# A change to a kernel

A Trainium2 kernel in raw Bass. Each change is traced through the code before it is run; then its result is given, and at the end why.

## The inputs

From the reference program:

~~~python
kernel_name = 'mk_xattn_ffn_d1_seqx_r8_990b0e'
~~~

The reference program's inputs, by name, type and shape:

~~~text
x: float32 [4, 256, 256]
ctx_1024: float32 [4, 256, 128]
L0_xattn_Wq: float32 [128, 128]
L0_xattn_bq: float32 [128]
L0_xattn_Wk: float32 [128, 128]
L0_xattn_bk: float32 [128]
L0_ffn_router_gate: float32 [8, 256]
L0_ffn_expert_gate_up: float32 [8, 256, 256]
L0_ffn_expert_down: float32 [8, 128, 256]
~~~

## The kernel

This version passes the check below. Parts that the changes do not touch are left out, as marked.

~~~python
import concourse.bass as bass
from concourse import mybir
from contextlib import ExitStack
def cross_attention_moe_kernel(
    nc: bass.Bass,
    x: bass.AP,
    ctx_feats: bass.AP,
    Wq: bass.AP,
    bq: bass.AP,
    Wk: bass.AP,
    bk: bass.AP,
    router_gate: bass.AP,
    gate_up: bass.AP,
    down: bass.AP,
    out: bass.AP,
):
# ... lines 17 to 21 left out
    P = 128
    B, L, N = x.shape
    D = Wq.shape[0]
    E = router_gate.shape[0]
    I = down.shape[1]
    EPS = 1e-5
    PAIRS = B // 2
    LT = L // P
    NT = N // P
    TP = 2 * LT
    TOK = 2 * L
# ... lines 33 to 40 stand in the diff
        def sb(name, shape, dt=f32):
            return ctx.enter_context(nc.sbuf_tensor(name, shape, dt))
        def sem(name):
            return ctx.enter_context(nc.semaphore(name))
        x_sb = sb("x_sb", [P, B * LT, N])
        x1_sb = sb("x1_sb", [P, B * LT, N])
        out_sb = sb("out_sb", [P, B * LT, N])
        ctx_sb = sb("ctx_sb", [P, B * NT, D])
        wqk_sb = sb("wqk_sb", [P, 2, D])
        bias_sb = sb("bias_sb", [P, 2])
        gate_sb = sb("gate_sb", [E, N])
        gu_raw = sb("gu_raw", [P, E, NT, 2 * I])
        down_raw = sb("down_raw", [P, E, N])
        gu_hi = sb("gu_hi", [P, E, NT, 2, I], f32r)
# ... lines 55 to 60 stand in the diff
        expert_id = sb("expert_id", [P, TP, E])
        wqkT = sb("wqkT", [P, 2, P])
        gateT = sb("gateT", [P, NT, 2, E], f32r)
        ctxT = sb("ctxT", [P, 2 * N])
        qT = sb("qT", [P, 2 * N])
        kT = sb("kT", [P, 2 * N])
        stats = sb("stats", [P, TP, 6])
        mean_var = sb("mean_var", [P, TP, 2])
        var_eps = sb("var_eps", [P, TP])
        rstd = sb("rstd", [P, TP])
        ln = sb("ln", [P, TP, N])
        lnT = sb("lnT", [P, 2, NT, L])
        neg_max = sb("neg_max", [P, TP])
        probs = sb("probs", [P, TP, N])
        denom = sb("denom", [P, TP])
        rdenom = sb("rdenom", [P, TP])
        probsT = sb("probsT", [P, 2, NT, N])
        stats2 = sb("stats2", [P, TP, 6])
        mean_var2 = sb("mean_var2", [P, TP, 2])
        var_eps2 = sb("var_eps2", [P, TP])
        rstd2 = sb("rstd2", [P, TP])
        hs = sb("hs", [P, TP, N])
        hsT_hi = sb("hsT_hi", [P, PAIRS, NT, TOK], f32r)
        hsT_lo = sb("hsT_lo", [P, PAIRS, NT, TOK], f32r)
        logits_lo = sb("logits_lo", [P, TP, E])
        logits = sb("logits", [P, TP, E])
# ... lines 87 to 97 left out
        scoresT = sb("scoresT", [E, TOK])
        score_row = sb("score_row", [1, PAIRS, E, TOK])
# ... lines 100 to 103 left out
        h = sb("h", [P, 2, TOK])
        h_hi = sb("h_hi", [P, 2, TOK], f32r)
        h_lo = sb("h_lo", [P, 2, TOK], f32r)
        def bank(name, shape):
            return ctx.enter_context(nc.psum_tensor(name, shape, f32))
        ps_g = [bank(f"ps_g{i}", [P, TOK]) for i in range(2)]
# ... lines 110 to 119 stand in the diff
        att_filled = sem("att_filled")
        act_drained = sem("act_drained")
        dve_drained = sem("dve_drained")
# ... lines 123 to 132 stand in the diff
        scores_ready = sem("scores_ready")
        row_ready = sem("row_ready")
        gu_hi_ready = sem("gu_hi_ready")
        gu_lo_ready = sem("gu_lo_ready")
        down_hi_ready = sem("down_hi_ready")
        down_lo_ready = sem("down_lo_ready")
        gu_filled = sem("gu_filled")
        tanh_ready = sem("tanh_ready")
        bc_ready = sem("bc_ready")
        scaled_ready = sem("scaled_ready")
        gated_ready = sem("gated_ready")
        h_ready = sem("h_ready")
        h_hi_ready = sem("h_hi_ready")
        h_lo_ready = sem("h_lo_ready")
        down_done = sem("down_done")
        out_ps0_ready = sem("out_ps0_ready")
# ... lines 149 to 164 stand in the diff
            return BANKS[BANK[p, name]]
# ... lines 166 to 180 stand in the diff
        @block.sync
        def _(sp):
            def load_gu(i):
                es = slice(i * EL, (i + 1) * EL)
                sp.dma_start(gu_raw[:, es], gate_up[es].rearrange("e (k q) f -> q e k f", q=P)).then_inc(gu_in[i], 16)
# ... lines 186 to 199 stand in the diff
            for b in range(B):
                sp.wait_ge(out_ready, b + 1)
                sp.dma_start(out[b].rearrange("(t q) n -> q t n", q=P),
                             out_sb[:, b * LT:(b + 1) * LT, :]).then_inc(stored[b], 16)
            for b in range(B):
                sp.wait_ge(stored[b], 16)
        @block.gpsimd
        def _(pool):
            nc.gpsimd.memset(ident[:], 0.0).then_inc(consts, 1)
            nc.gpsimd.memset(minus_half[:], -0.5).then_inc(consts, 1)
            pool.wait_ge(consts, 1)
# ... lines 211 to 223 stand in the diff
                                        ALU.subtract).then_inc(gu_lo_ready, 1)
            def down_lo_part(e):
                pool.wait_ge(down_hi_ready, e + 1)
                nc.gpsimd.tensor_tensor(down_lo[:, e], down_raw[:, e], down_hi[:, e].bitcast(f32),
                                        ALU.subtract).then_inc(down_lo_ready, 1)
            def broadcast(U):
                p, e = divmod(U, E)
                if e == 0:
                    pool.wait_ge(row_ready, 16 * (p + 1))
# ... lines 233 to 255 stand in the diff
                nc.gpsimd.tensor_tensor(h_lo[:, U % 2], h[:, U % 2], h_hi[:, U % 2].bitcast(f32),
                                        ALU.subtract).then_inc(h_lo_ready, 1)
                if U + 1 < E:
                    down_lo_part(U + 1)
                if U + 4 < E:
                    gu_lo_part(U + 4)
        @block.tensor
        def _(pe):
# ... lines 264 to 280 stand in the diff
                elif name[:2] in ("LT", "AT"):
# ... lines 282 to 291 stand in the diff
                            last = nc.tensor.transpose(v[:, c, t * P:(t + 1) * P],
                                                       src[:, bi * LT + t, c * P:(c + 1) * P], ident[:])
                elif name[0] == "M":
                    bi = int(name[1])
                    wait_drained(pe, p, f"LT{bi}")
                    wait_drained(pe, p, f"AT{bi}")
                    for t in range(LT):
                        for c in range(NT):
                            last = nc.tensor.matmul(dst[:, t * N:(t + 1) * N], lnT[:, bi, c, t * P:(t + 1) * P],
# ... lines 301 to 353 stand in the diff
                    pe.wait_ge(hi_ready, 2 * (p + 1))
                if p == 0:
# ... lines 356 to 363 stand in the diff
                            wait_drained(pe, p, "H1")
                        last = nc.tensor.matmul(dst[:], w[:, e, c, half], a[:, p, c],
# ... lines 366 to 380 stand in the diff
                    cols = slice(j * P, (j + 1) * P)
                    dst = ps_out[j // 2][:, (j % 2) * N:(j % 2 + 1) * N]
                    terms = ((h_lo, down_hi), (h_hi, down_lo), (h_hi, down_hi))
                    for i, (a, w) in enumerate(terms):
                        last = nc.tensor.matmul(dst, a[:, U % 2, cols], w[:, e],
                                                start=(e == 0 and i == 0 and j % 2 == 0),
                                                stop=(e == E - 1 and i == 2), skip_group_check=True)
                    if j == TP - 1:
                        last.then_inc(down_done, 1)
                    elif e == E - 1 and j % 2 == 1:
                        last.then_inc(out_ps0_ready, 1)
            for U in range(UNITS + 2):
# ... lines 393 to 435 stand in the diff
                                             bias=neg_max[:, j:j + 1],
                                             accum_out=denom[:, j:j + 1]).then_inc(exp_ready, 1)
                    act.wait_ge(exp_ready, 4 * p + 2 * bi + 2)
                    act.sem_inc(act_drained, 1)
                elif name in ("H0", "H1"):
                    bi = int(name[1])
                    act.wait_ge(att_filled, filled(p, name))
                    v = bank_of(p, name)[:].rearrange("q (k r) -> q k r", k=NT)
                    nc.scalar.copy(hsT_hi[:, p, :, bi * L:(bi + 1) * L], v).then_inc(hi_ready, 1)
                elif name == "logits":
                    act.wait_ge(gap_ready, p + 1)
                    nc.scalar.activation(e_gap[:], gap[:], ACT.Exp).then_inc(egap_ready, 1)
                elif name == "scoresT":
                    act.wait_ge(att_filled, filled(p, name))
# ... lines 450 to 479 stand in the diff
                    act.wait_ge(down_done, U - 1)
                nc.scalar.copy(h_hi[:, U % 2], h[:, U % 2]).then_inc(h_hi_ready, 1)
        @block.vector
        def _(dve):
            steps = [0]
            def step(ins):
                ins.then_inc(dve_step, 1)
                steps[0] += 1
                dve.wait_ge(dve_step, steps[0])
            def mean_and_var(src, tiles, st, mv, ve):
                for i, j in enumerate(tiles):
                    ins = nc.vector.bn_stats(st[:, j], src(j))
                    ins.then_inc(dve_step, 1)
                    steps[0] += 1
                dve.wait_ge(dve_step, steps[0])
                for j in tiles:
                    ins = nc.vector.bn_aggr(mv[:, j], st[:, j])
                    ins.then_inc(dve_step, 1)
                    steps[0] += 1
# ... lines 499 to 528 stand in the diff
                    step(nc.vector.reciprocal(rdenom[:, 2 * bi:2 * bi + 2], denom[:, 2 * bi:2 * bi + 2]))
# ... lines 530 to 536 stand in the diff
                    dve.wait_ge(att_filled, filled(p, name))
                    ins = nc.vector.tensor_tensor(x1_sb[:, t0:t0 + LT].rearrange("q t n -> q (t n)"),
                                                  bank_of(p, name)[:],
                                                  x_sb[:, t0:t0 + LT].rearrange("q t n -> q (t n)"), ALU.add)
                    ins.then_inc(dve_drained, 1)
                    dve.wait_ge(dve_drained, drain_count(p, name))
                    mean_and_var(x1t, [bi * LT, bi * LT + 1], stats2, mean_var2, var_eps2)
                elif name in ("H0", "H1"):
                    bi = int(name[1])
                    dve.wait_ge(hi_ready, 2 * p + bi + 1)
                    v = bank_of(p, name)[:].rearrange("q (k r) -> q k r", k=NT)
                    cols = slice(bi * L, (bi + 1) * L)
                    nc.vector.tensor_tensor(hsT_lo[:, p, :, cols], v, hsT_hi[:, p, :, cols].bitcast(f32),
                                            ALU.subtract).then_inc(dve_drained, 1)
# ... lines 551 to 558 stand in the diff
                step(nc.vector.tensor_copy(logits_lo[:], parts[:, :, 1]))
                nc.vector.tensor_tensor(logits[:], parts[:, :, 0], logits_lo[:], ALU.add).then_inc(dve_drained, 1)
                dve.wait_ge(dve_drained, drain_count(p, "logits"))
                for j in range(TP):
                    ins = nc.vector.max(top[:, j], logits[:, j])
                    ins.then_inc(dve_step, 1)
# ... lines 565 to 570 stand in the diff
                    steps[0] += 1
                dve.wait_ge(dve_step, steps[0])
                step(nc.vector.tensor_copy(top_id[:], top_no[:, :, 0:2]))
                for r in range(2):
                    ins = nc.vector.tensor_tensor(is_top[:, r], expert_id[:],
                                                  top_id[:, :, r:r + 1].broadcast_to([P, TP, E]), ALU.is_equal)
                    ins.then_inc(dve_step, 1)
                    steps[0] += 1
                dve.wait_ge(egap_ready, p + 1)
                step(nc.vector.tensor_scalar(one_e[:], e_gap[:], 1.0, 2.0, ALU.add, ALU.mult))
                step(nc.vector.reciprocal(w_top[:, :, 0], one_e[:]))
                step(nc.vector.tensor_tensor(w_top[:, :, 1], w_top[:, :, 0], e_gap[:], ALU.mult))
                for r in range(2):
                    ins = nc.vector.tensor_tensor(w_is_top[:, r], is_top[:, r],
                                                  w_top[:, :, r:r + 1].broadcast_to([P, TP, E]), ALU.mult)
                    ins.then_inc(dve_step, 1)
# ... lines 587 to 616 stand in the diff
            norm_x1(0, 1)
            att(0, "H0")
# ... lines 619 to 632 stand in the diff
                if i == 0:
                    dve.wait_ge(out_ps0_ready, p + 1)
                else:
                    dve.wait_ge(down_done, (p + 1) * E)
                nc.vector.tensor_tensor(out_sb[:, t0:t0 + LT], ps_out[i][:].rearrange("q (t n) -> q t n", t=LT), x1_sb[:, t0:t0 + LT],
                                        ALU.add).then_inc(out_ready, 1)
            for U in range(UNITS):
                dve.wait_ge(tanh_ready, U + 1)
                dve.wait_ge(bc_ready, U + 1)
                nc.vector.scalar_tensor_tensor(out=scaled[:], in0=tanh_g[:, U % 2], scalar=1.0, in1=score_bc[:, U % 2],
                                               op0=ALU.add, op1=ALU.mult).then_inc(scaled_ready, 1)
                dve.wait_ge(scaled_ready, U + 1)
                nc.vector.tensor_tensor(gated[:], ps_g[U % 2][:], scaled[:], ALU.mult).then_inc(gated_ready, 1)
                dve.wait_ge(gated_ready, U + 1)
                dve.wait_ge(gu_filled, 2 * U + 2)
                if U >= 2:
                    dve.wait_ge(h_lo_ready, U - 1)
# ... lines 650 to 657 stand in the diff
                    norm_x1(1, 0)
                    norm_x1(1, 1)
# ... lines 660 to 666 stand in the diff
                    finish(0, 1)
            finish(1, 0)
            finish(1, 1)
_INS = ['x', 'ctx_1024', 'L0_xattn_Wq', 'L0_xattn_bq', 'L0_xattn_Wk', 'L0_xattn_bk',
        'L0_ffn_router_gate', 'L0_ffn_expert_gate_up', 'L0_ffn_expert_down']
_OUTS = [((4, 256, 256), 'float32')]
def kernel(**inputs):
# ... lines 674 to 683 left out
    for i, (shape, dtype) in enumerate(_OUTS):
# ... lines 685 to 690 left out
~~~

## The check

Each version is built for the chip and then run in the instruction-level simulator with its race detector on. The run must end, and the outputs must be finite and agree with the reference within bounds. A version can fail by a data race, a semaphore race, a deadlock, NaN or inf, wrong values, a read of memory that it has not written, or a refusal by the build. The simulator fills memory that was never written with NaN and refuses most reads of bytes that still belong to an earlier tile.

## Change 1, to the kernel above

~~~diff
--- before.py
+++ after.py
@@ -33,8 +33,6 @@
     UNITS = PAIRS * E
     GU_LOADS = 4
     WARM_UP = 8
-    ROUTED_FROM = 4
-    ROUTER = TP * NT * 2
     EL = E // GU_LOADS
     ctx = ExitStack()
     with ctx:
@@ -55,6 +53,7 @@
         gu_lo = sb("gu_lo", [P, E, NT, 2, I], f32r)
         down_hi = sb("down_hi", [P, E, N], f32r)
         down_lo = sb("down_lo", [P, E, N], f32r)
+        warm = sb("warm", [P, P])
         ident = sb("ident", [P, P])
         minus_half = sb("minus_half", [P, TP])
         expert_no = sb("expert_no", [P, TP, E], mybir.dt.int32)
@@ -110,10 +109,13 @@
         ps_u = [bank(f"ps_u{i}", [P, TOK]) for i in range(2)]
         ps_out = [bank(f"ps_out{i}", [P, 2 * N]) for i in range(2)]
         ps_a = [bank(f"ps_a{i}", [P, TOK]) for i in range(2)]
-        x_in = [sem(f"x_in{p}") for p in range(PAIRS)]
+        x_in = [sem(f"x_in{b}") for b in range(3)]
         ctx_in = [sem(f"ctx_in{p}") for p in range(PAIRS)]
-        wqk_in = sem("wqk_in")
-        small_in = sem("small_in")
+        wq_in = sem("wq_in")
+        wk_in = sem("wk_in")
+        warm_ready = sem("warm_ready")
+        bias_in = sem("bias_in")
+        gate_in = sem("gate_in")
         gu_in = [sem(f"gu_in{i}") for i in range(GU_LOADS)]
         down_in = [sem(f"down_in{i}") for i in range(2)]
         consts = sem("consts")
@@ -123,10 +125,12 @@
         dve_step = sem("dve_step")
         var_ready = sem("var_ready")
         rstd_ready = sem("rstd_ready")
-        ln_ready = sem("ln_ready")
+        ln_ready = [sem(f"ln_ready{p}") for p in range(PAIRS)]
+        hs_ready = sem("hs_ready")
         max_ready = sem("max_ready")
         exp_ready = sem("exp_ready")
-        probs_ready = sem("probs_ready")
+        rdenom_ready = sem("rdenom_ready")
+        probs_ready = [sem(f"probs_ready{p}") for p in range(PAIRS)]
         hi_ready = sem("hi_ready")
         gap_ready = sem("gap_ready")
         egap_ready = sem("egap_ready")
@@ -149,16 +153,15 @@
         out_ready = sem("out_ready")
         stored = [sem(f"stored{b}") for b in range(B)]
         BANKS = [ps_out[0], ps_g[0], ps_u[0], ps_g[1], ps_u[1], ps_out[1], ps_a[0], ps_a[1]]
-        READER = {"wqkT": "dve", "gateT": "dve", "ctxT": "act", "q": "act", "k": "act", "E0": "act", "E1": "act",
-                  "LT0": "dve", "LT1": "dve", "AT0": "act", "AT1": "act", "M0": "dve", "M1": "dve",
-                  "H0": "dve", "H1": "dve", "logits": "dve", "scoresT": "act"}
-        FILLS = [(0, "ctxT"), (0, "wqkT"), (0, "q"), (0, "k"), (0, "gateT"), (0, "E0"), (0, "E1"), (0, "LT0"),
-                 (0, "LT1"), (0, "AT0"), (0, "AT1"), (0, "M0"), (0, "M1"), (1, "ctxT"), (1, "q"), (1, "k"),
-                 (0, "H0"), (0, "H1"), (1, "E0"), (1, "E1"), (0, "logits"), (0, "scoresT"), (1, "LT0"), (1, "LT1"),
-                 (1, "AT0"), (1, "AT1"), (1, "M0"), (1, "M1"), (1, "H0"), (1, "H1"), (1, "logits"), (1, "scoresT")]
+        FILLS = [(0, "ctxT0"), (0, "wq"), (0, "ctxT1"), (0, "wk"), (0, "q0"), (0, "k0"), (0, "q1"), (0, "k1"),
+                 (0, "gateT"), (0, "E0"), (0, "E1"), (0, "LT0"), (0, "AT0"), (0, "LT1"), (0, "AT1"), (0, "M0"),
+                 (0, "M1"), (1, "ctxT"), (1, "q"), (1, "k"), (1, "LT0"), (0, "H0"), (0, "H1"), (1, "LT1"),
+                 (1, "E0"), (1, "E1"), (0, "logits"), (1, "AT0"), (1, "AT1"), (0, "scoresT"), (1, "M0"), (1, "M1"),
+                 (1, "H0"), (1, "H1"), (1, "logits"), (1, "scoresT")]
+        DVE_READS = ("wq", "wk", "k0", "gateT", "M0", "M1", "H0", "H1", "logits")
         BANK = {}
         for use in FILLS:
-            in_six = use[0] == 0 and use[1] not in ("wqkT", "gateT", "logits", "scoresT")
+            in_six = use[0] == 0 and use[1] not in ("wq", "wk", "gateT")
             turn = sum((b < 6) == in_six for b in BANK.values())
             BANK[use] = turn % 6 if in_six else 6 + turn % 2
         def bank_of(p, name):
@@ -166,15 +169,19 @@
         def filled(p, name):
             return FILLS.index((p, name)) + 1
         def drain_count(p, name):
-            return sum(READER[n] == READER[name] for _, n in FILLS[:filled(p, name)])
+            return sum((n in DVE_READS) == (name in DVE_READS) for _, n in FILLS[:filled(p, name)])
         def wait_drained(eng, p, name):
-            eng.wait_ge(act_drained if READER[name] == "act" else dve_drained, drain_count(p, name))
+            eng.wait_ge(dve_drained if name in DVE_READS else act_drained, drain_count(p, name))
         def wait_bank_free(eng, p, name):
             before = [u for u in FILLS[:filled(p, name) - 1] if BANK[u] == BANK[p, name]]
             if before:
                 wait_drained(eng, *before[-1])
-        WOVEN = {1: (["LT0", "LT1", "AT0", "AT1"], ["M0", "M1"]), 4: (["H0"], ["H1"]), 7: (["scoresT"], [])}
-        ROUTED = {0: 0, 6: 1}
+        WOVEN = {0: ([(1, "AT0"), (1, "AT1"), (0, "scoresT")], []), 1: ([(1, "M0"), (1, "M1")], []),
+                 4: ([(1, "H0")], [(1, "H1")]), 5: ([(1, "logits")], []), 7: ([(1, "scoresT")], [])}
+        def batch(name):
+            return int(name[-1])
+        def pair_cols(name):
+            return slice(batch(name) * N, (batch(name) + 1) * N) if name[-1].isdigit() else slice(0, 2 * N)
         def gu_src(e):
             return gu_raw[:, e].rearrange("p k (i two) -> p k two i", two=2)
         block = ctx.enter_context(nc.Block())
@@ -186,14 +193,23 @@
             def load_rows(dst, src, p, done):
                 sp.dma_start(dst[:, p * TP:(p + 1) * TP, :],
                              src[2 * p:2 * p + 2].rearrange("b (t q) n -> q (b t) n", q=P)).then_inc(done, 16)
+            def load_down(i):
+                es = slice(i * E // 2, (i + 1) * E // 2)
+                sp.dma_start(down_raw[:, es], down[es].rearrange("e i n -> i e n")).then_inc(down_in[i], 16)
             load_rows(ctx_sb, ctx_feats, 0, ctx_in[0])
-            load_rows(x_sb, x, 0, x_in[0])
+            sp.dma_start(wqk_sb[:, 1], Wk).then_inc(wk_in, 16)
+            sp.dma_start(bias_sb[:, 0:1], bq.rearrange("(d o) -> d o", o=1)).then_inc(bias_in, 16)
+            sp.dma_start(bias_sb[:, 1:2], bk.rearrange("(d o) -> d o", o=1)).then_inc(bias_in, 16)
+            sp.dma_start(x_sb[:, LT:2 * LT, :], x[1].rearrange("(t q) n -> q t n", q=P)).then_inc(x_in[1], 16)
+            sp.dma_start(gate_sb[:], router_gate).then_inc(gate_in, 16)
+            load_rows(ctx_sb, ctx_feats, 1, ctx_in[1])
             load_gu(0)
+            load_rows(x_sb, x, 1, x_in[2])
             load_gu(1)
-            load_rows(ctx_sb, ctx_feats, 1, ctx_in[1])
-            load_rows(x_sb, x, 1, x_in[1])
+            load_down(0)
             load_gu(2)
             load_gu(3)
+            load_down(1)
             for p in range(PAIRS):
                 wait_drained(sp, p, "scoresT")
                 sp.dma_start(score_row[0:1, p], scoresT[:]).then_inc(row_ready, 16)
@@ -211,13 +227,15 @@
             nc.gpsimd.affine_select(out=ident[:], in_=ident[:], compare_op=ALU.not_equal, fill=1.0, base=0,
                                     pattern=[[-1, P]], channel_multiplier=1).then_inc(consts, 1)
             nc.gpsimd.iota(expert_no[:], pattern=[[0, TP], [1, E]], base=0, channel_multiplier=0).then_inc(consts, 1)
-            def inv_sqrt(n, src, dst):
+            def inv_sqrt(n, src, dst, t0, t1):
                 pool.wait_ge(var_ready, n)
-                nc.gpsimd.tensor_tensor(dst[:], src[:], minus_half[:], ALU.pow).then_inc(rstd_ready, 1)
-            def inv_sqrt_batch(n, bi):
-                pool.wait_ge(var_ready, n)
-                t = slice(bi * LT, (bi + 1) * LT)
-                nc.gpsimd.tensor_tensor(rstd2[:, t], var_eps2[:, t], minus_half[:, t], ALU.pow).then_inc(rstd_ready, 1)
+                nc.gpsimd.tensor_tensor(dst[:, t0:t1], src[:, t0:t1], minus_half[:, t0:t1],
+                                        ALU.pow).then_inc(rstd_ready, 1)
+            def ln_pair_1(t0, t1):
+                pool.wait_ge(att_filled, filled(0, "LT1"))
+                for j in range(t0, t1):
+                    nc.gpsimd.tensor_scalar(ln[:, j], x_sb[:, TP + j], mean_var[:, j, 0:1], rstd[:, j:j + 1],
+                                            ALU.subtract, ALU.mult).then_inc(ln_ready[1], 1)
             def gu_lo_part(e):
                 pool.wait_ge(gu_hi_ready, e + 1)
                 nc.gpsimd.tensor_tensor(gu_lo[:, e], gu_src(e), gu_hi[:, e].bitcast(f32),
@@ -233,23 +251,26 @@
                 if U >= 2:
                     pool.wait_ge(scaled_ready, U - 1)
                 nc.gpsimd.partition_broadcast(score_bc[:, U % 2], score_row[0:1, p, e], P).then_inc(bc_ready, 1)
-            inv_sqrt(1, var_eps, rstd)
+            inv_sqrt(1, var_eps, rstd, 0, LT)
+            inv_sqrt(2, var_eps, rstd, LT, TP)
             gu_lo_part(0)
-            inv_sqrt_batch(2, 0)
-            inv_sqrt_batch(3, 1)
-            gu_lo_part(1)
-            gu_lo_part(2)
+            inv_sqrt(3, var_eps, rstd, 0, TP)
+            pool.wait_ge(rstd_ready, 3)
+            inv_sqrt(4, var_eps2, rstd2, 0, LT)
+            ln_pair_1(0, LT)
+            inv_sqrt(5, var_eps2, rstd2, LT, TP)
+            ln_pair_1(LT, TP)
+            for e in range(1, 4):
+                gu_lo_part(e)
             down_lo_part(0)
-            inv_sqrt(4, var_eps, rstd)
-            gu_lo_part(3)
             broadcast(0)
             for U in range(UNITS):
                 if U + 1 < UNITS:
                     broadcast(U + 1)
                 if U == 1:
-                    inv_sqrt_batch(5, 0)
+                    inv_sqrt(6, var_eps2, rstd2, 0, LT)
                 if U == 2:
-                    inv_sqrt_batch(6, 1)
+                    inv_sqrt(7, var_eps2, rstd2, LT, TP)
                 pool.wait_ge(h_hi_ready, U + 1)
                 if U >= 2:
                     pool.wait_ge(down_done, U - 1)
@@ -264,17 +285,31 @@
             def att(p, name):
                 wait_bank_free(pe, p, name)
                 dst = bank_of(p, name)
-                if name == "ctxT":
+                if name[:4] == "ctxT":
                     pe.wait_ge(ctx_in[p], 16)
-                    for j in range(TP):
-                        last = nc.tensor.transpose(dst[:, j * P:(j + 1) * P], ctx_sb[:, p * TP + j], ident[:])
-                elif name in ("q", "k"):
-                    wait_drained(pe, p, "ctxT")
-                    last = nc.tensor.matmul(dst[:], wqkT[:, "qk".index(name)], ctxT[:], start=True, stop=True)
+                    t0 = pair_cols(name).start // P
+                    for j in range(t0, pair_cols(name).stop // P):
+                        last = nc.tensor.transpose(dst[:, (j - t0) * P:(j - t0 + 1) * P], ctx_sb[:, p * TP + j],
+                                                   ident[:])
+                elif name in ("wq", "wk"):
+                    pe.wait_ge(wq_in if name == "wq" else wk_in, 16)
+                    last = nc.tensor.transpose(dst[:, 0:P], wqk_sb[:, "qk".index(name[1])], ident[:])
+                elif name == "gateT":
+                    pe.wait_ge(gate_in, 16)
+                    for c in range(NT):
+                        last = nc.tensor.transpose(dst[:, c * E:(c + 1) * E], gate_sb[:, c * P:(c + 1) * P],
+                                                   ident[0:E, 0:E])
+                elif name[0] in "qk":
+                    wait_drained(pe, 0, "w" + name[0])
+                    wait_drained(pe, p, "ctxT" + name[1:])
+                    cols = pair_cols(name)
+                    last = nc.tensor.matmul(dst[:, 0:cols.stop - cols.start], wqkT[:, "qk".index(name[0])],
+                                            ctxT[:, cols], start=True, stop=True)
                 elif name[0] == "E":
-                    wait_drained(pe, p, "q")
-                    wait_drained(pe, p, "k")
-                    o = int(name[1]) * N
+                    digit = name[1] if p == 0 else ""
+                    wait_drained(pe, p, "q" + digit)
+                    wait_drained(pe, p, "k" + digit)
+                    o = batch(name) * N
                     for t in range(NT):
                         last = nc.tensor.matmul(dst[:, t * N:(t + 1) * N], qT[:, o + t * P:o + (t + 1) * P],
                                                 kT[:, o:o + N], start=True, stop=True)
@@ -282,10 +317,10 @@
                     bi = int(name[2])
                     if name[0] == "L":
                         src = ln
-                        pe.wait_ge(ln_ready, p * 2 * TP + (bi + 1) * LT)
+                        pe.wait_ge(ln_ready[p], (bi + 1) * LT)
                     else:
                         src = probs
-                        pe.wait_ge(probs_ready, 2 * p + bi + 1)
+                        pe.wait_ge(probs_ready[p], bi + 1)
                     v = dst[:].rearrange("q (k r) -> q k r", k=NT)
                     for t in range(2):
                         for c in range(NT):
@@ -301,53 +336,36 @@
                                                     probsT[:, bi, c], start=(c == 0), stop=(c == NT - 1))
                 elif name[0] == "H":
                     bi = int(name[1])
-                    pe.wait_ge(ln_ready, p * 2 * TP + TP + (bi + 1) * LT)
+                    pe.wait_ge(hs_ready, p * TP + (bi + 1) * LT)
                     v = dst[:].rearrange("q (k r) -> q k r", k=NT)
                     for t in range(LT):
                         for c in range(NT):
                             last = nc.tensor.transpose(v[:, c, t * P:(t + 1) * P],
                                                        hs[:, bi * LT + t, c * P:(c + 1) * P], ident[:])
+                elif name == "logits":
+                    pe.wait_ge(hi_ready, 2 * (p + 1))
+                    wait_drained(pe, 0, "gateT")
+                    for part, hsT in enumerate((hsT_hi, hsT_lo)):
+                        if part == 1:
+                            wait_drained(pe, p, "H1")
+                        for j in range(TP):
+                            for c in range(NT):
+                                last = nc.tensor.matmul(dst[:, j * 2 * E:(j + 1) * 2 * E],
+                                                        hsT[:, p, c, j * P:(j + 1) * P],
+                                                        gateT[:, c].rearrange("q s e -> q (s e)"),
+                                                        start=(part + j + c == 0),
+                                                        stop=(part == 1 and c == NT - 1), skip_group_check=True)
                 else:
                     pe.wait_ge(scores_ready, p + 1)
                     for j in range(TP):
                         last = nc.tensor.transpose(dst[0:E, j * P:(j + 1) * P], scores[:, j], ident[:])
                 last.then_inc(att_filled, 1)
-            def router_product(p, n):
-                j, (part, c) = n // (2 * NT), divmod(n % (2 * NT), NT)
-                if n == 0:
-                    wait_bank_free(pe, p, "logits")
-                if n == 0 or (p, n) == (0, NT):
-                    wait_drained(pe, p, "H1")
-                ins = nc.tensor.matmul(bank_of(p, "logits")[:, j * 2 * E:(j + 1) * 2 * E],
-                                       (hsT_hi, hsT_lo)[part][:, p, c, j * P:(j + 1) * P],
-                                       gateT[:, c].rearrange("q s e -> q (s e)"),
-                                       start=(n % (2 * NT) == 0), stop=(n % (2 * NT) == 2 * NT - 1))
-                if n == ROUTER - 1:
-                    ins.then_inc(att_filled, 1)
+            pe.wait_ge(warm_ready, 1)
+            for _ in range(WARM_UP):
+                nc.tensor.matmul(ps_out[0][:, 0:P], warm[:], warm[:], start=True, stop=True)
             pe.wait_ge(consts, 4)
-            for _ in range(WARM_UP):
-                nc.tensor.matmul(ps_out[0][:, 0:P], ident[:], ident[:], start=True, stop=True)
-            att(0, "ctxT")
-            pe.wait_ge(wqk_in, 32)
-            for i in range(2):
-                last = nc.tensor.transpose(bank_of(0, "wqkT")[:, i * P:(i + 1) * P], wqk_sb[:, i], ident[:])
-            last.then_inc(att_filled, 1)
-            wait_drained(pe, 0, "wqkT")
-            for name in ("q", "k"):
-                att(0, name)
-            pe.wait_ge(small_in, 16 * 3)
-            for c in range(NT):
-                last = nc.tensor.transpose(bank_of(0, "gateT")[:, c * E:(c + 1) * E], gate_sb[:, c * P:(c + 1) * P],
-                                           ident[0:E, 0:E])
-            last.then_inc(att_filled, 1)
-            for name in ("E0", "E1", "LT0", "LT1", "AT0", "AT1", "M0", "M1"):
-                att(0, name)
-            for name in ("ctxT", "q", "k"):
-                att(1, name)
-            att(0, "H0")
-            att(0, "H1")
-            att(1, "E0")
-            att(1, "E1")
+            for p, name in FILLS[:FILLS.index((0, "logits")) + 1]:
+                att(p, name)
             def gate_up_unit(U):
                 p, e = divmod(U, E)
                 if e == 0:
@@ -356,8 +374,9 @@
                     pe.wait_ge(gu_lo_ready, e + 1)
                 if U >= 2:
                     pe.wait_ge(h_ready, U - 1)
+                if U == 1:
+                    wait_drained(pe, 0, "logits")
                 terms = [(w, a, c) for w, a in ((gu_lo, hsT_hi), (gu_hi, hsT_hi), (gu_hi, hsT_lo)) for c in range(NT)]
-                steps = 2 * len(terms)
                 for half, dst in enumerate((ps_g[U % 2], ps_u[U % 2])):
                     for i, (w, a, c) in enumerate(terms):
                         if e == 0 and half == 0 and i == 2 * NT:
@@ -366,15 +385,13 @@
                                                 start=(i == 0), stop=(i == len(terms) - 1))
                         if i == len(terms) - 1:
                             last.then_inc(gu_filled, 1)
-                        if U in ROUTED and ROUTED_FROM <= half * len(terms) + i:
-                            n = half * len(terms) + i - ROUTED_FROM
-                            for r in range(2 * n, min(2 * n + 2, ROUTER)):
-                                router_product(ROUTED[U], r)
             def down_unit(U):
                 p, e = divmod(U, E)
                 pe.wait_ge(h_lo_ready, U + 1)
                 if p == 0:
                     pe.wait_ge(down_lo_ready, e + 1)
+                if U == 0:
+                    wait_drained(pe, 0, "scoresT")
                 if e == 0 and p > 0:
                     pe.wait_ge(out_ready, 2 * p)
                 for j in range(TP):
@@ -393,43 +410,40 @@
                 before_down, after_down = WOVEN.get(U, ([], []))
                 if U < UNITS:
                     gate_up_unit(U)
-                if U == 1:
-                    att(0, "scoresT")
-                for name in before_down:
-                    att(1, name)
+                for p, name in before_down:
+                    att(p, name)
                 if U >= 2:
                     down_unit(U - 2)
-                for name in after_down:
-                    att(1, name)
+                for p, name in after_down:
+                    att(p, name)
         @block.scalar
         def _(act):
-            act.dma_start(wqk_sb[:, 0], Wq).then_inc(wqk_in, 16)
-            act.dma_start(wqk_sb[:, 1], Wk).then_inc(wqk_in, 16)
-            act.dma_start(bias_sb[:, 0:1], bq.rearrange("(d o) -> d o", o=1)).then_inc(small_in, 16)
-            act.dma_start(bias_sb[:, 1:2], bk.rearrange("(d o) -> d o", o=1)).then_inc(small_in, 16)
-            act.dma_start(gate_sb[:], router_gate).then_inc(small_in, 16)
+            act.dma_start(wqk_sb[:, 0], Wq).then_inc(wq_in, 16)
+            act.dma_start(x_sb[:, 0:LT, :], x[0].rearrange("(t q) n -> q t n", q=P)).then_inc(x_in[0], 16)
             nc.scalar.preload_act_table(ACT.Exp)
-            for i in range(2):
-                es = slice(i * E // 2, (i + 1) * E // 2)
-                act.dma_start(down_raw[:, es], down[es].rearrange("e i n -> i e n")).then_inc(down_in[i], 16)
+            def split_gu(e):
+                if e % EL == 0:
+                    act.wait_ge(gu_in[e // EL], 16)
+                nc.scalar.copy(gu_hi[:, e], gu_src(e)).then_inc(gu_hi_ready, 1)
             def att(p, name):
-                if name in ("ctxT", "AT0", "AT1"):
-                    src = bank_of(p, name)
+                src = bank_of(p, name)
+                if name[:4] == "ctxT":
                     act.wait_ge(att_filled, filled(p, name))
-                    if name == "ctxT":
-                        nc.scalar.copy(ctxT[:], src[:]).then_inc(act_drained, 1)
-                    else:
-                        nc.scalar.copy(probsT[:, int(name[2])].rearrange("q k r -> q (k r)"), src[:]).then_inc(act_drained, 1)
-                elif name in ("q", "k"):
+                    cols = pair_cols(name)
+                    nc.scalar.copy(ctxT[:, cols], src[:, 0:cols.stop - cols.start]).then_inc(act_drained, 1)
+                elif name[0] in "qk":
                     act.wait_ge(att_filled, filled(p, name))
-                    act.wait_ge(small_in, 16 * 3)
-                    i = "qk".index(name)
-                    nc.scalar.activation((qT, kT)[i][:], bank_of(p, name)[:], ACT.Identity,
+                    act.wait_ge(bias_in, 16 * 2)
+                    i, cols = "qk".index(name[0]), pair_cols(name)
+                    nc.scalar.activation((qT, kT)[i][:, cols], src[:, 0:cols.stop - cols.start], ACT.Identity,
                                          bias=bias_sb[:, i:i + 1]).then_inc(act_drained, 1)
+                elif name[:2] in ("LT", "AT"):
+                    act.wait_ge(att_filled, filled(p, name))
+                    nc.scalar.copy((lnT if name[0] == "L" else probsT)[:, batch(name)].rearrange("q k r -> q (k r)"),
+                                   src[:]).then_inc(act_drained, 1)
                 elif name in ("E0", "E1"):
                     bi = int(name[1])
                     act.wait_ge(max_ready, 2 * p + bi + 1)
-                    src = bank_of(p, name)
                     for t in range(2):
                         j = 2 * bi + t
                         nc.scalar.activation(probs[:, j], src[:, t * N:(t + 1) * N], ACT.Exp,
@@ -450,30 +464,46 @@
                     if p > 0:
                         act.wait_ge(row_ready, 16 * p)
                     nc.scalar.copy(scoresT[:], bank_of(p, name)[0:E, :]).then_inc(act_drained, 1)
-            for name in ("ctxT", "q", "k", "E0", "E1", "AT0", "AT1"):
+            def normalise_pair_1():
+                act.wait_ge(rdenom_ready, 1)
+                for j in range(TP):
+                    ins = nc.scalar.activation(probs[:, j], probs[:, j], ACT.Copy, scale=rdenom[:, j:j + 1])
+                    if j % LT == LT - 1:
+                        ins.then_inc(probs_ready[1], 1)
+            for name in ("ctxT0", "ctxT1", "q0", "q1", "k1", "E0", "LT0", "E1", "AT0", "LT1", "AT1"):
                 att(0, name)
-            for name in ("ctxT", "q", "k"):
+            split_gu(0)
+            for name in ("ctxT", "q", "k", "LT0"):
                 att(1, name)
             att(0, "H0")
             att(0, "H1")
+            att(1, "LT1")
             att(1, "E0")
             att(1, "E1")
+            split_gu(1)
+            att(0, "logits")
+            normalise_pair_1()
+            split_gu(2)
             for U in range(UNITS):
                 act.wait_ge(gu_filled, 2 * U + 1)
                 if U >= 2:
                     act.wait_ge(scaled_ready, U - 1)
                 nc.scalar.activation(tanh_g[:, U % 2], ps_g[U % 2][:], ACT.Tanh, scale=0.5).then_inc(tanh_ready, 1)
                 if U == 0:
-                    att(0, "logits")
-                    att(0, "scoresT")
                     att(1, "AT0")
                     att(1, "AT1")
+                    att(0, "scoresT")
+                    split_gu(3)
+                if U in (1, 2):
+                    split_gu(2 * U + 2)
+                    split_gu(2 * U + 3)
                 if U == 4:
                     att(1, "H0")
                 if U == 5:
                     att(1, "H1")
+                if U == 6:
+                    att(1, "logits")
                 if U == 7:
-                    att(1, "logits")
                     att(1, "scoresT")
                 act.wait_ge(h_ready, U + 1)
                 if U >= 2:
@@ -499,30 +529,34 @@
                 dve.wait_ge(dve_step, steps[0])
                 t = slice(tiles[0], tiles[-1] + 1)
                 nc.vector.tensor_scalar_add(ve[:, t], mv[:, t, 1], EPS).then_inc(var_ready, 1)
-            def normalise(n, src, tiles, mv, rs, dst):
+            def normalise(n, src, tiles, mv, rs, dst, ready):
                 dve.wait_ge(rstd_ready, n)
                 for j in tiles:
                     nc.vector.tensor_scalar(dst[:, j], src(j), mv[:, j, 0:1], rs[:, j:j + 1],
-                                            ALU.subtract, ALU.mult).then_inc(ln_ready, 1)
+                                            ALU.subtract, ALU.mult).then_inc(ready, 1)
             def att(p, name):
-                def xt(j):
-                    return x_sb[:, p * TP + j]
                 def x1t(j):
                     return x1_sb[:, p * TP + j]
-                if name == "ctxT":
-                    dve.wait_ge(x_in[p], 16)
-                    mean_and_var(xt, list(range(TP)), stats, mean_var, var_eps)
+                if name in ("wq", "wk"):
+                    dve.wait_ge(att_filled, filled(p, name))
+                    nc.vector.tensor_copy(wqkT[:, "qk".index(name[1])], bank_of(p, name)[:, 0:P]).then_inc(dve_drained, 1)
+                elif name == "k0":
+                    dve.wait_ge(att_filled, filled(p, name))
+                    dve.wait_ge(bias_in, 16 * 2)
+                    nc.vector.tensor_scalar(kT[:, 0:N], bank_of(p, name)[:, 0:N], bias_sb[:, 1:2], None,
+                                            ALU.add).then_inc(dve_drained, 1)
+                elif name == "gateT":
+                    dve.wait_ge(att_filled, filled(p, name))
+                    gate_ps = bank_of(p, name)[:, 0:NT * E].rearrange("q (c e) -> q c e", c=NT)
+                    step(nc.vector.tensor_copy(gateT[:, :, 0], gate_ps))
+                    nc.vector.tensor_tensor(gateT[:, :, 1], gate_ps, gateT[:, :, 0].bitcast(f32),
+                                            ALU.subtract).then_inc(dve_drained, 1)
                 elif name in ("E0", "E1"):
                     bi = int(name[1])
                     dve.wait_ge(att_filled, filled(p, name))
                     nc.vector.tensor_reduce(neg_max[:, 2 * bi:2 * bi + 2],
                                             bank_of(p, name)[:].rearrange("q (t n) -> q t n", t=2),
                                             AX.X, ALU.max, negate=True).then_inc(max_ready, 1)
-                elif name in ("LT0", "LT1"):
-                    bi = int(name[2])
-                    dve.wait_ge(att_filled, filled(p, name))
-                    nc.vector.tensor_copy(lnT[:, bi].rearrange("q k r -> q (k r)"),
-                                          bank_of(p, name)[:]).then_inc(dve_drained, 1)
                 elif name in ("AT0", "AT1"):
                     bi = int(name[2])
                     dve.wait_ge(exp_ready, 4 * p + 2 * bi + 2)
@@ -530,7 +564,7 @@
                     for t in range(2):
                         j = 2 * bi + t
                         last = nc.vector.tensor_scalar(probs[:, j], probs[:, j], rdenom[:, j:j + 1], None, ALU.mult)
-                    last.then_inc(probs_ready, 1)
+                    last.then_inc(probs_ready[0], 1)
                 elif name in ("M0", "M1"):
                     bi = int(name[1])
                     t0 = p * TP + bi * LT
@@ -551,8 +585,8 @@
                 elif name == "logits":
                     route(p)
             def norm_x1(p, bi):
-                normalise(3 * p + 2 + bi, lambda j: x1_sb[:, p * TP + j], [bi * LT, bi * LT + 1],
-                          mean_var2, rstd2, hs)
+                normalise(2 * p + 4 + bi, lambda j: x1_sb[:, p * TP + j], [bi * LT, bi * LT + 1],
+                          mean_var2, rstd2, hs, hs_ready)
             def route(p):
                 dve.wait_ge(att_filled, filled(p, "logits"))
                 parts = bank_of(p, "logits")[:, 0:TP * 2 * E].rearrange("q (t s e) -> q t s e", t=TP, s=2)
@@ -565,6 +599,9 @@
                     steps[0] += 1
                 dve.wait_ge(dve_step, steps[0])
                 nc.vector.tensor_tensor(gap[:], top[:, :, 1], top[:, :, 0], ALU.subtract).then_inc(gap_ready, 1)
+                if p == 0:
+                    dve.wait_ge(exp_ready, 2 * TP)
+                    nc.vector.reciprocal(rdenom[:], denom[:]).then_inc(rdenom_ready, 1)
                 for j in range(TP):
                     ins = nc.vector.max_index(top_no[:, j], top[:, j], logits[:, j])
                     ins.then_inc(dve_step, 1)
@@ -587,30 +624,30 @@
                     steps[0] += 1
                 dve.wait_ge(dve_step, steps[0])
                 nc.vector.tensor_tensor(scores[:], w_is_top[:, 0], w_is_top[:, 1], ALU.add).then_inc(scores_ready, 1)
-            def split_gu(e):
-                if e % EL == 0:
-                    dve.wait_ge(gu_in[e // EL], 16)
-                nc.vector.tensor_copy(gu_hi[:, e], gu_src(e)).then_inc(gu_hi_ready, 1)
             def split_down(e):
                 if e % (E // 2) == 0:
                     dve.wait_ge(down_in[e // (E // 2)], 16)
                 nc.vector.tensor_copy(down_hi[:, e], down_raw[:, e]).then_inc(down_hi_ready, 1)
+            def xt(j):
+                return x_sb[:, j]
+            nc.vector.memset(warm[:], 0.0).then_inc(warm_ready, 1)
             dve.wait_ge(consts, 4)
             step(nc.vector.tensor_copy(expert_id[:], expert_no[:]))
-            dve.wait_ge(att_filled, 2)
-            nc.vector.tensor_copy(wqkT[:].rearrange("q a b -> q (a b)"),
-                                  bank_of(0, "wqkT")[:, 0:2 * P]).then_inc(dve_drained, 1)
-            att(0, "ctxT")
-            normalise(1, lambda j: x_sb[:, j], list(range(TP)), mean_var, rstd, ln)
-            dve.wait_ge(att_filled, filled(0, "gateT"))
-            gate_ps = bank_of(0, "gateT")[:, 0:NT * E].rearrange("q (c e) -> q c e", c=NT)
-            step(nc.vector.tensor_copy(gateT[:, :, 0], gate_ps))
-            nc.vector.tensor_tensor(gateT[:, :, 1], gate_ps, gateT[:, :, 0].bitcast(f32),
-                                    ALU.subtract).then_inc(dve_drained, 1)
-            for name in ("E0", "E1", "AT0", "LT0", "AT1", "LT1"):
+            for name in ("wq", "wk", "k0"):
                 att(0, name)
-            for e in range(3):
-                split_gu(e)
+            for bi in range(2):
+                dve.wait_ge(x_in[bi], 16)
+                mean_and_var(xt, [bi * LT, bi * LT + 1], stats, mean_var, var_eps)
+            att(0, "E0")
+            normalise(1, xt, [0, 1], mean_var, rstd, ln, ln_ready[0])
+            att(0, "E1")
+            att(0, "AT0")
+            normalise(2, xt, [2, 3], mean_var, rstd, ln, ln_ready[0])
+            att(0, "AT1")
+            dve.wait_ge(ln_ready[0], TP)
+            dve.wait_ge(x_in[2], 16)
+            mean_and_var(lambda j: x_sb[:, TP + j], list(range(TP)), stats, mean_var, var_eps)
+            att(0, "gateT")
             att(0, "M0")
             att(0, "M1")
             norm_x1(0, 0)
@@ -619,14 +656,8 @@
             att(0, "H1")
             att(1, "E0")
             att(1, "E1")
-            att(1, "ctxT")
-            split_down(0)
-            split_gu(3)
             att(0, "logits")
-            normalise(4, lambda j: x_sb[:, TP + j], list(range(TP)), mean_var, rstd, ln)
-            for name in ("AT0", "AT1", "LT0", "LT1"):
-                att(1, name)
-            for e in range(1, E):
+            for e in range(E):
                 split_down(e)
             def finish(p, i):
                 t0 = p * TP + i * LT
@@ -650,8 +681,6 @@
                 nc.vector.tensor_tensor(h[:, U % 2], ps_u[U % 2][:], gated[:], ALU.mult).then_inc(h_ready, 1)
                 if U == 0:
                     att(1, "M0")
-                    for e in range(4, E):
-                        split_gu(e)
                 if U == 1:
                     att(1, "M1")
                 if U == 2:
@@ -660,7 +689,7 @@
                 if U == 4:
                     att(1, "H0")
                     att(1, "H1")
-                if U == 6:
+                if U == 5:
                     att(1, "logits")
                 if U == E + 1:
                     finish(0, 0)
~~~

### Trace

1. Hunks in order.
- Constants: `ROUTED_FROM` and `ROUTER` go.
- Buffers and semaphores: `warm` [P, P] is added. `x_in` has three semaphores, Wq, Wk, bias and gate loads get separate ones, and `ln_ready` and `probs_ready` become pairs. `hs_ready`, `rdenom_ready` and `warm_ready` are new.
- Banks: `FILLS` is reordered, `DVE_READS` replaces `READER`, and logits and scoresT of pair 0 join the six banks.
- `WOVEN` is rewritten.
- Sync: the load order changes and `down` loads move here.
- Pool: `inv_sqrt` takes a tile range, and `ln_pair_1` normalises pair 1 on Pool.
- PE: warm-up uses `warm`; fills follow `FILLS`; the router runs whole; two drain waits are added in the units.
- ACT: takes LT copies, the `gu_hi` splits and pair 1's probability scaling.
- DVE: takes wq, wk and k0, computes pair 0's statistics per batch, and adds a reciprocal in `route`.

2. Banks by hand. Six-set: ctxT0→0, ctxT1→1, q0→2, k0→3, q1→4, k1→5, E0→0, E1→1, LT0→2, AT0→3, LT1→4, AT1→5, M0→0, M1→1, H0→2, H1→3, logits→4, scoresT→5. The pair: wq→6, wk→7, gateT→6, then pair 1 ctxT→7, q→6, k→7, LT0→6, LT1→7, E0→6, E1→7, and so on alternating. Hence pair 0 logits sits in `ps_u[1]` and scoresT in `ps_out[1]`.

3. Do the units write those banks too early? Unit 0 writes `ps_g[0]` (M1) and `ps_u[0]` (H0); the logits fill already waited for H1's drain, which counts both. Unit 1 writes `ps_g[1]` (H1) and `ps_u[1]`, behind `if U == 1: wait_drained(pe, 0, "logits")`. Down unit 0 has `wait_drained(pe, 0, "scoresT")` before `ps_out[1]`. All three are covered.

4. Does the PE fill order match `att_filled`? The loop runs through (0, logits), number 27. `WOVEN` then gives AT0 28, AT1 29, scoresT 30, M0 31, M1 32 (U=1), H0 33 and H1 34 (U=4), logits 35, scoresT 36. These are the list's numbers.

5. Do drain counts match the order of drains? DVE: wq, wk, k0, gateT, M0, M1, H0, H1, logits, then pair 1; the calls agree. ACT calls E0, LT0, E1, while the list has E0, E1, LT0. So value 7 comes from LT0 although a waiter for E1 asks 7. The only user is M1 (bank 1), issued on PE after M0, which waits for LT0 at 8 and AT0 at 9; value 8 comes from E1, and 9 from AT0 after it. The mismatch does no harm. Pair 1: ctxT, q, k, LT0, LT1, E0, E1, AT0, AT1, then scoresT; equal to the list.

6. `var_ready` and `rstd_ready`. `mean_and_var` runs for batch 0 (1), batch 1 (2), pair 1 (3), M0 (4), M1 (5), pair 1's M0 (6) and M1 (7). Pool waits 1..7 in that order. `normalise` uses 1 and 2, and `norm_x1` uses `2 * p + 4 + bi` = 4, 5, 6, 7. Agreed.

7. Can pair 1 statistics overwrite values in use? DVE first waits `ln_ready[0]` ≥ 4, so the reads of `mean_var` and `rstd` are complete; Pool's reads of `var_eps` precede `rstd_ready` 2, awaited earlier. Pool overwrites `rstd` only after `var_ready` 3, so behind that same wait.

8. `ln_pair_1` on Pool reads `x_sb` (DVE waited `x_in[2]` before `var_ready` 3), `mean_var`, and its own `rstd` after `pool.wait_ge(rstd_ready, 3)`. The Trainium skill's GPSIMD page demands such a wait only across cores; here the partitions are also the same. It writes `ln` after `att_filled` ≥ 14, when PE has transposed all pair 0 tiles. All operands are in SBUF, as Pool requires.

9. Reused pair buffers. `ctxT` is rewritten after fill 18, later than q/k at 5 to 8. `qT`/`kT` are rewritten after 19 and 20, later than E1 at 11. `lnT` is rewritten after 21 and 24, later than M1 at 17. `probs` is rewritten after `max_ready` 3, which follows fill 25, later than AT1 at 15. `probsT` follows fill 28. `hs` for pair 1 follows the drained H fills.

10. `normalise_pair_1`: DVE waits `exp_ready` ≥ 8 and writes `rdenom`; ACT waits `rdenom_ready` and scales `probs` in place, incrementing `probs_ready[1]` at j=1 and j=3. ACT is strict FIFO per the Trainium skill's PSUM page, so j=0 is covered by j=1's increment. A [P, 1] scale operand is what the skill's ScalarE page lists. ACT finished its exps before waiting on `gap_ready`, so DVE's wait is no cycle.

11. Router fill: `start=(part + j + c == 0)` clears the bank once. Other columns then find clear bits and overwrite, and part 1 adds. This is the single-`first_mm` idiom of the skill's PSUM page. The lo half waits for H1's drain.

12. Is there a deadlock? Pool's `gu_lo_part(0)` needs `split_gu(0)`, issued by ACT after AT1, needing only rstd 1 and 2. PE's (1, LT0) needs Pool after `var_ready` 4, from DVE's M0, which PE filled earlier. `gu_lo_part(3)` needs `split_gu(3)` in ACT's U=0, after tanh 0 and scoresT; PE's unit 0 needs only `gu_lo_ready` 1, and scoresT needs `route(0)`. `broadcast(0)` then follows. `gu_lo_part(4)` at Pool U=0 needs ACT U=1, whose tanh needs unit 1 with `gu_lo_ready` 2. DVE U=0 waits for fill 31, issued by PE at U=1 before any down unit. No cycle.

13. Late units: DVE U=4 waits `hi_ready` 4 from ACT U=5, after tanh 5; PE's unit 5 needs `h_ready` 4, already given. DVE U=5 in `route(1)` waits `egap_ready` 2 from ACT U=6; unit 6 needs `h_ready` 5, and ACT needs `h_ready` 6, issued before `route`. It ends in progress.

14. New names: `warm` is memset before `warm_ready`; bias waits for 32 from two loads. `kT[:, 0:N]` by DVE and the rest by ACT are both awaited by E0/E1. `split_gu` covers 0, 1, 2, 3, then 4, 5, 6, 7, assuming eight experts. `warm` adds 512 bytes per partition; eight banks remain.

15. Nothing found leads to a failure. The riskiest new access is Pool's overwrite of `ln`, closed by `pool.wait_ge(att_filled, filled(0, "LT1"))`; the swapped E1/LT0 drain order comes next, closed by M0's waits at 8 and 9. The forecast is a pass, with some doubt over builder treatment of the Copy activation's tensor scale.

Verdict before the run: it passes the check (chance of passing: 86 in 100).

### Result

The version passed the check.

## Why change 1 passed

A near version failed with a semaphore race:

~~~text
SemaphoreRace: Activation (I-894) waits for semaphore $108 small_in >= 32, which can be met by SP (I-54) (incremented it to 16), SP (I-55) (incremented it to 32) and also by SP (I-55) (incremented it to 32), SP (I-57) (incremented it to 48): on hardware the wait may pass after either.
~~~

From that version to this one:

~~~diff
--- before.py
+++ after.py
@@ -115,5 +115,6 @@
         wk_in = sem("wk_in")
         warm_ready = sem("warm_ready")
-        small_in = sem("small_in")
+        bias_in = sem("bias_in")
+        gate_in = sem("gate_in")
         gu_in = [sem(f"gu_in{i}") for i in range(GU_LOADS)]
         down_in = [sem(f"down_in{i}") for i in range(2)]
@@ -198,8 +199,8 @@
             load_rows(ctx_sb, ctx_feats, 0, ctx_in[0])
             sp.dma_start(wqk_sb[:, 1], Wk).then_inc(wk_in, 16)
-            sp.dma_start(bias_sb[:, 0:1], bq.rearrange("(d o) -> d o", o=1)).then_inc(small_in, 16)
-            sp.dma_start(bias_sb[:, 1:2], bk.rearrange("(d o) -> d o", o=1)).then_inc(small_in, 16)
+            sp.dma_start(bias_sb[:, 0:1], bq.rearrange("(d o) -> d o", o=1)).then_inc(bias_in, 16)
+            sp.dma_start(bias_sb[:, 1:2], bk.rearrange("(d o) -> d o", o=1)).then_inc(bias_in, 16)
             sp.dma_start(x_sb[:, LT:2 * LT, :], x[1].rearrange("(t q) n -> q t n", q=P)).then_inc(x_in[1], 16)
-            sp.dma_start(gate_sb[:], router_gate).then_inc(small_in, 16)
+            sp.dma_start(gate_sb[:], router_gate).then_inc(gate_in, 16)
             load_rows(ctx_sb, ctx_feats, 1, ctx_in[1])
             load_gu(0)
@@ -295,5 +296,5 @@
                     last = nc.tensor.transpose(dst[:, 0:P], wqk_sb[:, "qk".index(name[1])], ident[:])
                 elif name == "gateT":
-                    pe.wait_ge(small_in, 16 * 3)
+                    pe.wait_ge(gate_in, 16)
                     for c in range(NT):
                         last = nc.tensor.transpose(dst[:, c * E:(c + 1) * E], gate_sb[:, c * P:(c + 1) * P],
@@ -433,5 +434,5 @@
                 elif name[0] in "qk":
                     act.wait_ge(att_filled, filled(p, name))
-                    act.wait_ge(small_in, 16 * 2)
+                    act.wait_ge(bias_in, 16 * 2)
                     i, cols = "qk".index(name[0]), pair_cols(name)
                     nc.scalar.activation((qT, kT)[i][:, cols], src[:, 0:cols.stop - cols.start], ACT.Identity,
@@ -542,5 +543,5 @@
                 elif name == "k0":
                     dve.wait_ge(att_filled, filled(p, name))
-                    dve.wait_ge(small_in, 16 * 2)
+                    dve.wait_ge(bias_in, 16 * 2)
                     nc.vector.tensor_scalar(kT[:, 0:N], bank_of(p, name)[:, 0:N], bias_sb[:, 1:2], None,
                                             ALU.add).then_inc(dve_drained, 1)
~~~

The near version broke at the bias wait. The diff moves the bias and gate loads to the SP queue, and q and k need only the two bias loads.

The near version put all three loads on `small_in` and let ACT and DVE use `small_in, 16 * 2`. Its message says that ACT's wait for 32 can be met by I-54 and I-55, or by I-55 and I-57. By the order of the code these are likely the bq, bk and gate loads; the message prints only ids. The second combination would release the activation with the bq half of `bias_sb` not landed.

Here `bias_in` receives exactly two increments of 16, so `act.wait_ge(bias_in, 16 * 2)` and DVE's same wait need both. The gate load has `gate_in` with one increment and one wait of 16.

The deciding rule lies behind the message: among DMA loads in flight on one semaphore, an increment that a wait does not count must be ordered after the wait or after the increments that the wait counts, and the gate load's was ordered after neither. The Trainium skill's DMA page supplies the ground: completion is not FIFO per issuing engine, and DMAs sharing a semaphore can fill each other's count. In the earlier passing kernel `small_in` had three loads too, but every wait was `16 * 3`, the full total. The near version on a chip: not run.

The trace in hindsight. The forecast was right. Step 14 decided it with "bias waits for 32 from two loads", a short clause that does not say why the gate load must stay off that semaphore; step 15 ranked Pool's `ln` overwrite and the E1/LT0 drain order as riskier.

Step 12 is false in "PE's unit 0 needs only `gu_lo_ready` 1": the unit also waits `hi_ready` 2 and H1's drain. Both were already awaited by the logits fill, number 27, so no cycle follows.

Step 14 assumed eight experts; `E = router_gate.shape[0]` and the printed shape of `L0_ffn_router_gate`, [8, 256], give them. The pass settles, for the build and the simulator, the doubt about the Copy activation's tensor scale, and shows no deadlock there.

To carry over. When DMA loads are regrouped on semaphores, check that each wait equals the full total of every load on that semaphore, save those ordered after the wait or after the loads that it counts; otherwise a wait for part of the total needs a semaphore of its own.
